# A change to a kernel

A Trainium2 kernel in Tile for eight cores. Each change is traced through the code before it is run; then its result is given, and at the end why.

## The inputs

From the reference program:

~~~python
kernel_name = 'mk_xattn_ffn_d1_seqx_r4_768578'
~~~

The reference program's inputs, by name, type and shape, before any split over the cores:

~~~text
x: bfloat16 [4, 512, 256]
ctx_1024: bfloat16 [4, 512, 256]
L0_xattn_Wq: bfloat16 [256, 256]
L0_xattn_bq: bfloat16 [256]
L0_xattn_Wk: bfloat16 [256, 256]
L0_xattn_bk: bfloat16 [256]
L0_xattn_Wv: bfloat16 [256, 256]
L0_xattn_bv: bfloat16 [256]
L0_xattn_Wo: bfloat16 [256, 256]
L0_xattn_bo: bfloat16 [256]
L0_ffn_norm_w: bfloat16 [256]
L0_ffn_wq: bfloat16 [256, 2048]
L0_ffn_keys: bfloat16 [8, 64, 2, 128]
L0_ffn_expert_down: bfloat16 [4096, 256]
L0_ffn_expert_up: bfloat16 [4096, 256]
~~~

## The kernel

This version passes the check below.

~~~python
import concourse.bass as bass
import concourse.tile as tile
from concourse import mybir
from concourse.masks import make_identity
dt = mybir.dt
A = mybir.AluOpType
AF = mybir.ActivationFunctionType
F32, F32R, BF16, F16, I32 = dt.float32, dt.float32r, dt.bfloat16, dt.float16, dt.int32
AX = mybir.AxisListType
EPS = 1e-5
SHIFT = 4.0
R8 = ("core_a", "core_b", "hbm")
def input_shard_spec():
    return {
        "x": (("core_a", "core_b"), "hbm", None),
        "ctx_1024": (("core_a", "core_b"), None, None),
        "L0_ffn_wq": (None, R8),
        "L0_ffn_keys": (R8, None, None, None),
        "L0_ffn_expert_down": (R8, None),
    }
def kernel(tc, ins, outs):
    nc = tc.nc
    with tc.sbuf_pool(name="cst", bufs=1) as cst, tc.sbuf_pool(name="wk", bufs=2) as wk, tc.psum_pool(
        name="ps", bufs=1
    ) as pp:
        with tc.manual_schedule():
            body(tc, ins, outs, cst, wk, pp)
def body(tc, ins, outs, cst, wk, pp):
    nc = tc.nc
    V, S, G, T = nc.vector, nc.scalar, nc.gpsimd, nc.tensor
    x_in = ins["x"][0]
    c_in = ins["ctx_1024"][0]
    GROUPS = [list(range(8))]
    def sb(name, shape, d=BF16, tag=None):
        return cst.tile(shape, d, name=name, **({"tag": tag} if tag else {}))
    def pbig(name="big"):
        return pp.tile([128, 1024], F32, name=name, tag="big", bufs=2)
    def pone(d=F32, n=512):
        return pp.tile([128, n], d, name="one", tag="one", bufs=3)
    def pacc(name):
        return pp.tile([128, 512], F32, name=name, tag="acc", bufs=1)
    xs = sb("xs", [128, 2, 256])
    cs = sb("cs", [128, 4, 256])
    w_k, w_q, w_v, w_o = (sb(n, [128, 2, 256]) for n in ("w_k", "w_q", "w_v", "w_o"))
    rows = sb("rows", [4, 256])
    borow = sb("borow", [1, 256])
    nwb = sb("nwb", [128, 256])
    wq2 = sb("wq2", [128, 2, 256])
    keys = sb("keys", [64, 256])
    dn = sb("dn", [128, 4, 256])
    up = sb("up", [128, 32, 256])
    def ld(eng, t, src):
        eng.dma_start(out=t, in_=src)
    def wsrc(n):
        return ins[n].rearrange("(k p) n -> p k n", p=128)
    ld(nc.sync, xs[:], x_in.rearrange("(n p) d -> p n d", p=128))
    ld(nc.scalar, w_q[:], wsrc("L0_xattn_Wq"))
    ld(nc.sync, cs[:], c_in.rearrange("(n p) d -> p n d", p=128))
    ld(nc.sync, w_k[:], wsrc("L0_xattn_Wk"))
    for i, n in enumerate(("L0_xattn_bq", "L0_xattn_bk", "L0_xattn_bv", "L0_ffn_norm_w")):
        ld(nc.sync, rows[i : i + 1, :], ins[n][:].unsqueeze(0))
    ld(nc.sync, w_v[:], wsrc("L0_xattn_Wv"))
    ld(nc.sync, keys[:], ins["L0_ffn_keys"].rearrange("h n p d -> (h n) (p d)"))
    ld(nc.sync, wq2[:], wsrc("L0_ffn_wq"))
    ld(nc.sync, w_o[:], wsrc("L0_xattn_Wo"))
    ld(nc.sync, borow[:], ins["L0_xattn_bo"][:].unsqueeze(0))
    ld(nc.sync, dn[:], ins["L0_ffn_expert_down"].rearrange("(a b) d -> b a d", b=128))
    ld(nc.sync, nwb[:], ins["L0_ffn_norm_w"][:].unsqueeze(0).broadcast_to([128, 256]))
    usrc = ins["L0_ffn_expert_up"].rearrange("(j p) d -> p j d", j=32)
    def load_up():
        for i in range(2):
            ld(nc.scalar, up[:, 16 * i : 16 * i + 16, :], usrc[:, 16 * i : 16 * i + 16, :])
    idb = sb("idb", [128, 128], BF16)
    make_identity(nc, idb[:])
    mhalf = sb("mhalf", [128, 2], F32)
    V.memset(mhalf[:], -0.5)
    nshift = sb("nshift", [128, 1], F32)
    V.memset(nshift[:], -SHIFT)
    m0 = sb("m0", [128, 8], F32)
    V.memset(m0[:], 1.0)
    ones32 = sb("ones32", [1, 128], F32)
    V.memset(ones32[:], 1.0)
    avg = sb("avg", [128, 128], BF16)
    V.memset(avg[:], -1.0 / 256)
    idf = sb("idf", [128, 128], F32)
    make_identity(nc, idf[:])
    zer = sb("zer", [128, 512], BF16)
    V.memset(zer[:], 0.0)
    def warm(k):
        ps = pone()
        for _ in range(k):
            T.matmul(ps[:], zer[:, 0:128], zer[:], start=True, stop=True)
    warm(6)
    xmv = sb("xmv", [128, 2, 2], F32)
    xve = sb("xve", [128, 2], F32)
    xrs = sb("xrs", [128, 2], F32)
    xT = sb("xT", [128, 2, 256])
    xps = pone(BF16, 1024)
    for n in range(2):
        for k in range(2):
            T.transpose(xps[:, 256 * k + 128 * n : 256 * k + 128 * n + 128], xs[:, n, 128 * k : 128 * k + 128], idb[:])
    for n in range(2):
        st = wk.tile([128, 6], F32, name="st")
        V.bn_stats(st[:], xs[:, n, :])
        V.bn_aggr(xmv[:, n, :], st[:])
        if n == 0:
            V.tensor_copy(xT[:].rearrange("p k t -> p (k t)"), xps[:, 0:512])
    V.tensor_scalar(xve[:], xmv[:, :, 1], EPS, None, A.add)
    G.tensor_tensor(xrs[:], xve[:], mhalf[:], A.pow)
    msk = sb("msk", [128, 8], F32)
    G.affine_select(out=m0[:], in_=m0[:], pattern=[[-16, 8]], compare_op=A.is_ge, fill=0.0, base=0, channel_multiplier=1)
    G.affine_select(out=msk[:], in_=m0[:], pattern=[[16, 8]], compare_op=A.is_ge, fill=0.0, base=15, channel_multiplier=-1)
    vaug = sb("vaug", [128, 4, 16, 17], F16)
    G.memset(vaug[:], 1.0)
    qp = pbig("qp")
    for i in range(3):
        for k in range(2):
            T.matmul(
                qp[:, 256 * i : 256 * i + 256],
                avg[:] if i == 0 else xT[:, k, 128 * (i - 1) : 128 * i],
                w_q[:, k, :],
                start=(k == 0),
                stop=(k == 1),
            )
    cT = sb("cT", [128, 2, 512])
    for k in range(2):
        ps = pone(BF16, 1024)
        for n in range(4):
            T.transpose(ps[:, 128 * n : 128 * n + 128], cs[:, n, 128 * k : 128 * k + 128], idb[:])
        S.copy(cT[:, k, :], ps[:, 0:512])
    bcol = sb("bcol", [128, 2, 4], F32)
    bps = pone(BF16, 1024)
    for g in range(2):
        T.transpose(bps[:, 4 * g : 4 * g + 4], rows[:, 128 * g : 128 * g + 128], idb[:4, :4])
    V.tensor_copy(bcol[:], bps[:, 0:8].rearrange("p (g f) -> p g f", g=2))
    kT = sb("kT", [128, 2, 512], F32R)
    qbd = sb("qbd", [128, 2, 2, 8, 128], F32R, tag="sh4")
    qT = sb("qT", [128, 2, 128], F32)
    xsum = sb("xsum", [128, 2], F32)
    wmean = sb("wmean", [128, 256], F32)
    qrow = wk.tile([128, 2, 256], F32, name="qrow", bufs=1)
    qts = []
    def kproj(g):
        ps = pone()
        for k in range(2):
            T.matmul(ps[:], w_k[:, k, 128 * g : 128 * g + 128], cT[:, k, :], start=(k == 0), stop=(k == 1))
        S.activation(kT[:, g, :], ps[:], AF.Identity, bias=bcol[:, g, 1:2])
    kproj(0)
    V.tensor_scalar(xsum[:], xmv[:, :, 0], 256.0, None, A.mult)
    V.tensor_copy(wmean[:], qp[:, 0:256])
    for n in range(2):
        V.scalar_tensor_tensor(
            qrow[:, n, :], wmean[:], xsum[:, n : n + 1], qp[:, 256 * n + 256 : 256 * n + 512], A.mult, A.add
        )
        V.tensor_scalar(qrow[:, n, :], qrow[:, n, :], xrs[:, n : n + 1], None, A.mult)
        ps = pone() if n == 0 else pacc("qt")
        qts.append(ps)
        for g in range(2):
            T.transpose(ps[:, 128 * g : 128 * g + 128], qrow[:, n, 128 * g : 128 * g + 128], idf[:])
        if n == 0:
            kproj(1)
    for g in range(2):
        V.scalar_tensor_tensor(
            qbd[:, 0, g],
            qts[0][:, 128 * g : 128 * g + 128].unsqueeze(1).broadcast_to([128, 8, 128]),
            bcol[:, g, 0:1],
            msk[:].unsqueeze(2).broadcast_to([128, 8, 128]),
            A.add,
            A.mult,
        )
    for g in range(2):
        V.tensor_scalar(qT[:, g, :], qts[1][:, 128 * g : 128 * g + 128], bcol[:, g, 0:1], None, A.add)
    def qbd1():
        for g in range(2):
            G.tensor_tensor(
                qbd[:, 1, g],
                qT[:, g, :].unsqueeze(1).broadcast_to([128, 8, 128]),
                msk[:].unsqueeze(2).broadcast_to([128, 8, 128]),
                A.mult,
            )
    iop = sb("iop", [128, 128, 4], BF16)
    iok = sb("iok", [128, 64], I32)
    Ps = {}
    ops = {}
    def block(b):
        n, g, kb = b // 8, b // 4 % 2, b % 4
        if b % 4 == 0:
            Ps[n, g] = wk.tile([128, 4, 8, 128], F16, name="P", bufs=4)
        ps = pbig()
        for hf in range(2):
            T.matmul(
                ps[:, 512 * hf : 512 * hf + 512],
                kT[:, g, 128 * kb : 128 * kb + 128],
                qbd[:, n, g, 4 * hf : 4 * hf + 4, :],
                start=True,
                stop=True,
            )
        S.activation(Ps[n, g][:, kb].rearrange("p h t -> p (h t)"), ps[:], AF.Exp, bias=nshift[:], scale=0.25)
    def pv(n, g):
        if g == 0:
            ops[n] = pacc("ops")
        for h in range(8):
            hh = 8 * g + h
            for kb in range(4):
                T.matmul(ops[n][:, 17 * hh : 17 * hh + 17], Ps[n, g][:, kb, h, :], vaug[:, kb, hh, :], start=(kb == 0), stop=(kb == 3))
    def values(n):
        ps = pone()
        for k in range(2):
            T.matmul(ps[:, 0:256], cT[:, k, 128 * n : 128 * n + 128], w_v[:, k, :], start=(k == 0), stop=(k == 1))
        V.tensor_copy(vaug[:, n, :, 0:16], ps[:, 0:256].rearrange("p (h d) -> p h d", h=16))
    wqT = sb("wqT", [128, 2, 2, 128])
    kyT = sb("kyT", [128, 2, 64])
    wpay = sb("wpay", [128, 2, 256])
    ew = sb("ew", [128, 8, 2, 2, 2, 64])
    def fold1():
        ps = pone(BF16, 1024)
        for p in range(2):
            for k in range(2):
                i = 2 * p + k
                T.transpose(ps[:, 128 * i : 128 * i + 128], wq2[:, k, 128 * p : 128 * p + 128], idb[:])
            T.transpose(ps[:, 512 + 64 * p : 576 + 64 * p], keys[:, 128 * p : 128 * p + 128], idb[:64, :64])
        V.tensor_copy(kyT[:].rearrange("d p n -> d (p n)"), ps[:, 512:640])
        V.tensor_copy(wqT[:].rearrange("d p k e -> d (p k e)"), ps[:, 0:512])
    def fold2():
        ps = pone()
        for k in range(2):
            for p in range(2):
                i = 2 * k + p
                T.matmul(ps[:, 64 * i : 64 * i + 64], wqT[:, p, k, :], kyT[:, p, :], start=True, stop=True)
        for k in range(2):
            sl = slice(128 * k, 128 * k + 128)
            V.tensor_scalar(wpay[:, 0, sl], ps[:, sl], bcol[:, k, 3:4], None, A.mult)
            V.scalar_tensor_tensor(wpay[:, 1, sl], ps[:, sl], bcol[:, k, 3:4], wpay[:, 0, sl], A.mult, A.subtract)
        dst = ew[:].rearrange("q r a k p n -> q r (a k p n)")
        src = wpay[:].rearrange("q a f -> q (a f)")
        with tc.collective(replica_groups=GROUPS, shared_outs=[dst], sems=1) as cc:
            (recv,) = cc.sems
            cc.remote_dma_broadcast_einops(dst, src, remote_sem=recv, repeat="R p f -> S p R f")
            cc.wait_inc(recv, 16, acquire=[dst])
    dpay = sb("dpay", [128, 2, 4, 128])
    ed = sb("ed", [128, 8, 2, 4, 128])
    def down():
        ps = pone(BF16, 1024)
        for k in range(2):
            for a in range(4):
                i = 4 * k + a
                T.transpose(ps[:, 128 * i : 128 * i + 128], dn[:, a, 128 * k : 128 * k + 128], idb[:])
        V.tensor_copy(dpay[:].rearrange("d k j p -> d (k j p)"), ps[:])
        dst = ed[:].rearrange("q r k j p -> q r (k j p)")
        src = dpay[:].rearrange("q k j p -> q (k j p)")
        with tc.collective(replica_groups=GROUPS, shared_outs=[dst], sems=1) as cc:
            (recv,) = cc.sems
            cc.remote_dma_broadcast_einops(dst, src, remote_sem=recv, repeat="R p f -> S p R f")
            cc.wait_inc(recv, 16, acquire=[dst])
    wo32 = sb("wo32", [128, 2, 257], F32)
    bo32 = sb("bo32", [1, 257], F32)
    xc = sb("xc", [128, 2, 256], F32)
    wm = sb("wm", [128, 2], F32)
    def prep_o():
        G.tensor_copy(wo32[:, :, 0:256], w_o[:])
        G.tensor_copy(bo32[:, 0:256], borow[:])
        V.tensor_reduce(wm[:], w_o[:], AX.X, A.add)
        V.tensor_reduce(bo32[:, 256:257], borow[:], AX.X, A.add)
        V.tensor_scalar(wo32[:, :, 256], wm[:], 1.0 / 256, None, A.mult)
        V.tensor_scalar(bo32[:, 256:257], bo32[:, 256:257], 1.0 / 256, None, A.mult)
        for n in range(2):
            G.tensor_tensor(xc[:, n, :], xs[:, n, :], xmv[:, n, 0:1].broadcast_to([128, 256]), A.subtract)
    xnTb = sb("xnTb", [128, 2, 256], BF16)
    yhT = sb("yhT", [128, 2, 2, 128])
    ylT = sb("ylT", [128, 2, 2, 128])
    comb = sb("comb", [128, 2], F32)
    wsc = sb("wsc", [128, 2], F32)
    s89 = sb("s89", [128, 1], F32)
    V.memset(s89[:], 1.0)
    for i in (32, 96):
        V.memset(s89[i : i + 32, :], 8.0 / 9)
    ones = sb("ones", [1, 128], BF16)
    V.memset(ones[:], 1.0)
    niota = sb("niota", [1, 4, 128], BF16)
    G.iota(niota[:], [[0, 4], [-1, 128]], base=0, channel_multiplier=0, allow_small_or_imprecise_dtypes=True)
    oT = sb("oT", [128, 2, 2, 128], F32)
    pks = {}
    decs = {}
    def chain(n):
        ov = ops[n][:, 0:272].rearrange("p (h e) -> p h e", e=17)
        rec = wk.tile([128, 16], F32, name="rec")
        V.reciprocal(rec[:], ov[:, :, 16])
        o = wk.tile([128, 256], F32, name="o")
        V.tensor_tensor(
            o[:].rearrange("p (h d) -> p h d", h=16), ov[:, :, 0:16], rec[:].unsqueeze(2).broadcast_to([128, 16, 16]), A.mult
        )
        ps = pone()
        for k in range(2):
            T.transpose(ps[:, 128 * k : 128 * k + 128], o[:, 128 * k : 128 * k + 128], idf[:])
        pa = pone()
        T.matmul(pa[:, 0:257], ones32[:], bo32[:], start=True, stop=False)
        yield
        for k in range(2):
            V.tensor_scalar(oT[:, n, k, :], ps[:, 128 * k : 128 * k + 128], bcol[:, k, 2:3], None, A.add)
        for k in range(2):
            T.matmul(pa[:, 0:257], oT[:, n, k, :], wo32[:, k, :], start=False, stop=(k == 1))
        yield
        y = wk.tile([128, 256], F32, name="y")
        V.scalar_tensor_tensor(y[:], pa[:, 0:256], pa[:, 256:257], xc[:, n, :], A.subtract, A.add)
        pt = pone()
        for k in range(2):
            T.transpose(pt[:, 128 * k : 128 * k + 128], y[:, 128 * k : 128 * k + 128], idf[:])
        yield
        ptv = pt[:, 0:256].rearrange("p (k t) -> p k t", k=2)
        V.tensor_copy(yhT[:, n], ptv)
        V.tensor_tensor(ylT[:, n], ptv, yhT[:, n], A.subtract)
        pk = pks[n] = wk.tile([128, 16, 64], F32, name="pk")
        sps = []
        for p in range(2):
            sp = pone()
            sps.append(sp)
            i = 0
            for t, hl in ((yhT, 0), (yhT, 1), (ylT, 0)):
                for k in range(2):
                    T.matmul(sp[:], t[:, n, k, :], ew[:, :, hl, k, p, :], start=(i == 0), stop=(i == 5))
                    i += 1
        st = wk.tile([128, 6], F32, name="st")
        V.bn_stats(st[:], y[:])
        mv = wk.tile([128, 2], F32, name="mv")
        V.bn_aggr(mv[:], st[:])
        rs = wk.tile([128, 1], F32, name="rs")
        V.tensor_scalar(rs[:], mv[:, 1:2], 1.0 + EPS, EPS * EPS, A.mult, A.add)
        G.tensor_tensor(comb[:, n : n + 1], rs[:], mhalf[:, 0:1], A.pow)
        G.tensor_tensor(wsc[:, n : n + 1], comb[:, n : n + 1], s89[:], A.mult)
        yn = wk.tile([128, 256], F32, name="yn")
        G.tensor_tensor(yn[:], y[:], comb[:, n : n + 1].broadcast_to([128, 256]), A.mult)
        yb = wk.tile([128, 256], BF16, name="yb")
        G.tensor_tensor(yb[:], yn[:], nwb[:], A.mult)
        yield
        for p in range(2):
            V.scalar_tensor_tensor(
                pk[:, 8 * p : 8 * p + 8, :].bitcast(I32),
                sps[p][:].rearrange("p (a b) -> p a b", b=64).bitcast(I32),
                -64,
                iok[:].unsqueeze(1).broadcast_to([128, 8, 64]),
                A.bitwise_and,
                A.bitwise_or,
            )
        yield
        pt = pone(BF16, 1024)
        for k in range(2):
            T.transpose(pt[:, 128 * k : 128 * k + 128], yb[:, 128 * k : 128 * k + 128], idb[:])
        S.copy(xnTb[:, :, 128 * n : 128 * n + 128], pt[:, 0:256].rearrange("p (k t) -> p k t", k=2))
        yield
    dTs = {}
    def route(n):
        pk = pks[n]
        v = wk.tile([128, 16, 16], F32, name="v")
        for i in range(16):
            V.max(v[:, i, 0:8], pk[:, i, :])
            pk2 = wk.tile([128, 64], F32, name="pk2", bufs=4)
            V.match_replace(pk2[:], v[:, i, 0:8], pk[:, i, :], -3.0e38)
            V.max(v[:, i, 8:16], pk2[:])
            yield
        v1 = v[:, 0:8, :]
        v2 = v[:, 8:16, :]
        i1 = wk.tile([128, 8, 16], I32, name="i1")
        V.tensor_scalar(i1[:], v1.bitcast(I32), 63, 6, A.bitwise_and, A.logical_shift_left)
        i2 = wk.tile([128, 8, 16], I32, name="i2")
        V.tensor_scalar(i2[:], v2.bitcast(I32), 63, None, A.bitwise_and)
        yield
        lb = wk.tile([128, 5, 8], F32, name="lb")
        for i, (a, b) in enumerate(((3, 3), (15, 0), (0, 15), (7, 1), (1, 7))):
            V.tensor_tensor(lb[:, i, :], v1[:, :, a], v2[:, :, b], A.add)
        c0 = wk.tile([128, 8], F32, name="c0")
        V.tensor_reduce(c0[:], lb[:].rearrange("p i h -> p h i"), AX.X, A.max)
        c1 = wk.tile([128, 8], F32, name="c1")
        V.tensor_scalar(c1[:], c0[:], 65.0 / 64, None, A.mult)
        c = wk.tile([128, 8], F32, name="c")
        V.scalar_tensor_tensor(c[:], c0[:], 63.0 / 64, c1[:], A.mult, A.min)
        u = wk.tile([128, 8, 16], F32, name="u")
        V.tensor_tensor(u[:], v1, c[:].unsqueeze(2).broadcast_to([128, 8, 16]), A.subtract)
        sm = wk.tile([128, 8, 62], F32, name="sm", bufs=1)
        ei = wk.tile([128, 8, 62], I32, name="ei", bufs=1)
        off = 0
        for a0, na, nb in ((0, 2, 16), (2, 2, 5), (4, 4, 3), (8, 8, 1)):
            sl = slice(off, off + na * nb)
            off += na * nb
            shp = [128, 8, na, nb]
            V.tensor_tensor(
                sm[:, :, sl].rearrange("p h (a b) -> p h a b", a=na),
                u[:, :, a0 : a0 + na].unsqueeze(3).broadcast_to(shp),
                v2[:, :, 0:nb].unsqueeze(2).broadcast_to(shp),
                A.add,
            )
            V.tensor_tensor(
                ei[:, :, sl].rearrange("p h (a b) -> p h a b", a=na),
                i1[:, :, a0 : a0 + na].unsqueeze(3).broadcast_to(shp),
                i2[:, :, 0:nb].unsqueeze(2).broadcast_to(shp),
                A.bitwise_or,
            )
            yield
        sp = wk.tile([128, 8, 62], F32, name="sp", bufs=1)
        V.scalar_tensor_tensor(
            sp[:].rearrange("p a b -> p (a b)").bitcast(I32),
            sm[:].rearrange("p a b -> p (a b)").bitcast(I32),
            -4096,
            ei[:].rearrange("p a b -> p (a b)"),
            A.bitwise_and,
            A.bitwise_or,
        )
        w = wk.tile([128, 8, 16], F32, name="w")
        for h in range(8):
            V.max(w[:, h, 0:8], sp[:, h, :])
            sp2 = wk.tile([128, 62], F32, name="sp2", bufs=4)
            V.match_replace(sp2[:], w[:, h, 0:8], sp[:, h, :], -3.0e38)
            V.max(w[:, h, 8:16], sp2[:])
            yield
        dec = decs[n] = wk.tile([128, 3, 128], BF16, name="dec")
        di = wk.tile([128, 2, 128], I32, name="di")
        wf = w[:].rearrange("p h k -> p (h k)")
        V.tensor_scalar(di[:, 0, :], wf.bitcast(I32), 127, None, A.bitwise_and)
        V.tensor_scalar(di[:, 1, :], wf.bitcast(I32), 0xF80, 7, A.bitwise_and, A.logical_shift_right)
        V.tensor_copy(dec[:, 0:2, :], di[:])
        ws = wk.tile([128, 8, 16], F32, name="ws")
        V.tensor_tensor(ws[:], w[:], c[:].unsqueeze(2).broadcast_to([128, 8, 16]), A.add)
        V.tensor_scalar(dec[:, 2, :], ws[:].rearrange("p h k -> p (h k)"), 0.0, wsc[:, n : n + 1], A.max, A.mult)
        ps = pone(BF16, 1024)
        dTs[n] = dT = wk.tile([128, 3, 128], BF16, name="dT")
        for i in range(3):
            T.transpose(ps[:, 128 * i : 128 * i + 128], dec[:, i, :], idb[:])
        V.tensor_copy(dT[:].rearrange("p a b -> p (a b)"), ps[:, 0:384])
    gel = sb("gel", [128, 256, 32], BF16, tag="sh4")
    hid = sb("hid", [128, 256, 32], BF16)
    def hidden():
        for j in range(0, 32, 4):
            ps = pbig("H")
            for i in range(4):
                for k in range(2):
                    T.matmul(ps[:, 256 * i : 256 * i + 256], ed[:, j // 4, k, i, :], xnTb[:, k, :], start=(k == 0), stop=(k == 1))
            S.activation(gel[:, :, j : j + 4].rearrange("p t j -> p j t"), ps[:].rearrange("p (j t) -> p j t", j=4), AF.Gelu)
            yield
    AB = {}
    def wrow(c):
        n, ts = c // 4, slice(32 * (c % 4), 32 * (c % 4) + 32)
        Boh = wk.tile([128, 8, 32, 4], BF16, name="Boh")
        V.tensor_tensor(Boh[:], iop[:, 0:32, :].unsqueeze(1).broadcast_to([128, 8, 32, 4]), col(n, ts, 1, 32), A.is_equal)
        Bw = wk.tile([128, 8, 32, 4], BF16, name="Bw", bufs=3)
        G.tensor_tensor(Bw[:], Boh[:], col(n, ts, 2, 32), A.mult)
        AB[c] = [None, Bw]
    def col(n, ts, i, m):
        return dTs[n][:, i, ts].rearrange("p (a b) -> p a b", b=4).unsqueeze(2).broadcast_to([128, 8, m, 4])
    def onehot_dve(c):
        n, ts = c // 4, slice(32 * (c % 4), 32 * (c % 4) + 32)
        Aoh = wk.tile([128, 8, 128, 4], BF16, name="Aoh", tag="P", bufs=4)
        V.tensor_tensor(Aoh[:], iop[:].unsqueeze(1).broadcast_to([128, 8, 128, 4]), col(n, ts, 0, 128), A.is_equal)
        AB[c][0] = lambda t: Aoh[:, t // 4, :, t % 4]
    def onehot_act(c):
        n, t0 = c // 4, 32 * (c % 4)
        Aoh = wk.tile([128, 32, 128], BF16, name="Aoh", tag="P", bufs=4)
        AB[c][0] = lambda t: Aoh[:, t, :]
        for i in range(0, 32, 8):
            ps = pbig("pq")
            for f in range(2):
                t = t0 + i + 4 * f
                sl = ps[:, 512 * f : 512 * f + 512]
                T.matmul(sl, decs[n][:, 0, :], idb[:, t : t + 4].unsqueeze(2).broadcast_to([128, 4, 128]), start=True, stop=False)
                T.matmul(sl, ones[:], niota[:], start=False, stop=True)
            S.activation(Aoh[:, i : i + 8, :].rearrange("p t q -> p (t q)"), ps[:], AF.Derivative_Erf, scale=16.0)
    def gates(c, mul=V):
        Aoh, Bw = AB[c]
        gps = pbig("G")
        for t in range(32):
            T.matmul(gps[:, 32 * t : 32 * t + 32], Aoh(t), Bw[:, t // 4, :, t % 4], start=True, stop=True)
        gs = wk.tile([128, 32, 32], BF16, name="gs")
        S.copy(gs[:].rearrange("p t j -> p (t j)"), gps[:])
        mul.tensor_tensor(hid[:, 32 * c : 32 * c + 32, :], gs[:], gel[:, 32 * c : 32 * c + 32, :], A.mult)
    accs = {}
    def residual(n):
        acc = accs[n] = pacc("acc")
        T.matmul(acc[:, 0:256], idb[:], xs[:, n, :], start=True, stop=False)
        T.matmul(acc[:, 0:256], ones32[:], bo32[:, 0:256], start=False, stop=False)
        for k in range(2):
            T.matmul(acc[:, 0:256], oT[:, n, k, :], wo32[:, k, 0:256], start=False, stop=False)
    def finish(n):
        acc = accs[n]
        for j in range(32):
            T.matmul(acc[:, 0:256], hid[:, 128 * n : 128 * n + 128, j], up[:, j, :], start=False, stop=(j == 31))
        fin = wk.tile([128, 256], BF16, name="fin")
        S.copy(fin[:], acc[:, 0:256])
        every = sb(f"every{n}", [128, 8, 256])
        with tc.collective(replica_groups=GROUPS, shared_outs=[every[:]], sems=1) as cc:
            (recv,) = cc.sems
            cc.remote_dma_broadcast_einops(every[:], fin[:], remote_sem=recv, repeat="R p f -> S p R f")
            cc.wait_inc(recv, 16, acquire=[every[:]])
        dst = outs[0].rearrange("b s d -> (b s) d").rearrange("(r n p) d -> n p r d", r=8, n=2)
        nc.sync.dma_start(out=dst[n], in_=every[:])
    def adv(g, k=1):
        for _ in range(k):
            next(g, None)
    G.iota(iop[:], [[1, 128], [0, 4]], base=0, channel_multiplier=0, allow_small_or_imprecise_dtypes=True)
    G.iota(iok[:], [[1, 64]], base=0, channel_multiplier=0)
    block(0)
    block(1)
    fold1()
    fold2()
    values(0)
    values(1)
    block(2)
    values(2)
    values(3)
    prep_o()
    qbd1()
    block(3)
    down()
    block(4)
    block(5)
    pv(0, 0)
    for b in range(6, 10):
        block(b)
    load_up()
    pv(0, 1)
    c0, c1 = chain(0), chain(1)
    adv(c0)
    block(10)
    adv(c0)
    adv(c0)
    block(11)
    adv(c0)
    block(12)
    block(13)
    adv(c0)
    pv(1, 0)
    r0, r1 = route(0), route(1)
    adv(r0, 4)
    block(14)
    block(15)
    adv(r0, 4)
    adv(c0)
    pv(1, 1)
    adv(c1)
    adv(r0, 2)
    adv(c1)
    adv(r0, 3)
    adv(c1)
    adv(r0, 2)
    adv(c1)
    adv(r0, 4)
    adv(c1)
    adv(r0, 1)
    adv(c1)
    hg = hidden()
    adv(hg, 5)
    adv(r0, 100)
    adv(hg, 3)
    for c in range(4):
        wrow(c)
    onehot_dve(0)
    onehot_act(1)
    gates(0)
    onehot_dve(2)
    adv(r1, 4)
    gates(1, G)
    onehot_act(3)
    gates(2, G)
    gates(3, G)
    adv(r1, 6)
    residual(0)
    finish(0)
    residual(1)
    adv(r1, 100)
    for c in range(4, 8):
        wrow(c)
        if c == 4:
            onehot_dve(4)
    onehot_dve(6)
    onehot_act(5)
    gates(4)
    gates(5)
    onehot_act(7)
    gates(6)
    gates(7)
    finish(1)
~~~

## The check

Each version is built for the chip and then run in the instruction-level simulator with its race detector on. The run must end, and the outputs must be finite and agree with the reference within bounds. A version can fail by a data race, a semaphore race, a deadlock, NaN or inf, wrong values, a read of memory that it has not written, or a refusal by the build. The simulator fills memory that was never written with NaN and refuses most reads of bytes that still belong to an earlier tile. Tile gives a tile its slot at its first write; tiles of one tag take their slots in the order in which the code first writes them, while other ready work may be reordered; a deadlock over slots is found when the kernel is built.

## Change 1, to the kernel above

~~~diff
--- before.py
+++ after.py
@@ -70,6 +70,8 @@
     def load_up():
         for i in range(2):
             ld(nc.scalar, up[:, 16 * i : 16 * i + 16, :], usrc[:, 16 * i : 16 * i + 16, :])
+    zer = sb("zer", [128, 512], BF16)
+    V.memset(zer[:], 0.0)
     idb = sb("idb", [128, 128], BF16)
     make_identity(nc, idb[:])
     mhalf = sb("mhalf", [128, 2], F32)
@@ -84,13 +86,11 @@
     V.memset(avg[:], -1.0 / 256)
     idf = sb("idf", [128, 128], F32)
     make_identity(nc, idf[:])
-    zer = sb("zer", [128, 512], BF16)
-    V.memset(zer[:], 0.0)
     def warm(k):
         ps = pone()
         for _ in range(k):
             T.matmul(ps[:], zer[:, 0:128], zer[:], start=True, stop=True)
-    warm(6)
+    warm(4)
     xmv = sb("xmv", [128, 2, 2], F32)
     xve = sb("xve", [128, 2], F32)
     xrs = sb("xrs", [128, 2], F32)
@@ -122,7 +122,7 @@
                 start=(k == 0),
                 stop=(k == 1),
             )
-    cT = sb("cT", [128, 2, 512])
+    cT = sb("cT", [128, 2, 512], tag="ev0")
     for k in range(2):
         ps = pone(BF16, 1024)
         for n in range(4):
@@ -133,45 +133,49 @@
     for g in range(2):
         T.transpose(bps[:, 4 * g : 4 * g + 4], rows[:, 128 * g : 128 * g + 128], idb[:4, :4])
     V.tensor_copy(bcol[:], bps[:, 0:8].rearrange("p (g f) -> p g f", g=2))
-    kT = sb("kT", [128, 2, 512], F32R)
+    kT = sb("kT", [128, 2, 512], F32R, tag="ev1")
     qbd = sb("qbd", [128, 2, 2, 8, 128], F32R, tag="sh4")
     qT = sb("qT", [128, 2, 128], F32)
     xsum = sb("xsum", [128, 2], F32)
     wmean = sb("wmean", [128, 256], F32)
     qrow = wk.tile([128, 2, 256], F32, name="qrow", bufs=1)
-    qts = []
     def kproj(g):
         ps = pone()
         for k in range(2):
             T.matmul(ps[:], w_k[:, k, 128 * g : 128 * g + 128], cT[:, k, :], start=(k == 0), stop=(k == 1))
         S.activation(kT[:, g, :], ps[:], AF.Identity, bias=bcol[:, g, 1:2])
     kproj(0)
+    bqm = sb("bqm", [128, 2, 8], F32)
+    for g in range(2):
+        G.tensor_tensor(bqm[:, g, :], msk[:], bcol[:, g, 0:1].broadcast_to([128, 8]), A.mult)
     V.tensor_scalar(xsum[:], xmv[:, :, 0], 256.0, None, A.mult)
     V.tensor_copy(wmean[:], qp[:, 0:256])
-    for n in range(2):
+    def qnorm(n):
         V.scalar_tensor_tensor(
             qrow[:, n, :], wmean[:], xsum[:, n : n + 1], qp[:, 256 * n + 256 : 256 * n + 512], A.mult, A.add
         )
         V.tensor_scalar(qrow[:, n, :], qrow[:, n, :], xrs[:, n : n + 1], None, A.mult)
         ps = pone() if n == 0 else pacc("qt")
-        qts.append(ps)
         for g in range(2):
             T.transpose(ps[:, 128 * g : 128 * g + 128], qrow[:, n, 128 * g : 128 * g + 128], idf[:])
-        if n == 0:
-            kproj(1)
+        return ps
+    qt0 = qnorm(0)
     for g in range(2):
         V.scalar_tensor_tensor(
-            qbd[:, 0, g],
-            qts[0][:, 128 * g : 128 * g + 128].unsqueeze(1).broadcast_to([128, 8, 128]),
+            qbd[:, 0, g, 0:4],
+            qt0[:, 128 * g : 128 * g + 128].unsqueeze(1).broadcast_to([128, 4, 128]),
             bcol[:, g, 0:1],
-            msk[:].unsqueeze(2).broadcast_to([128, 8, 128]),
+            msk[:, 0:4].unsqueeze(2).broadcast_to([128, 4, 128]),
             A.add,
             A.mult,
         )
-    for g in range(2):
-        V.tensor_scalar(qT[:, g, :], qts[1][:, 128 * g : 128 * g + 128], bcol[:, g, 0:1], None, A.add)
+        for h in range(4, 8):
+            S.activation(qbd[:, 0, g, h], qt0[:, 128 * g : 128 * g + 128], AF.Identity, bias=bqm[:, g, h : h + 1], scale=msk[:, h : h + 1])
+    kproj(1)
     def qbd1():
+        qt1 = qnorm(1)
         for g in range(2):
+            V.tensor_scalar(qT[:, g, :], qt1[:, 128 * g : 128 * g + 128], bcol[:, g, 0:1], None, A.add)
             G.tensor_tensor(
                 qbd[:, 1, g],
                 qT[:, g, :].unsqueeze(1).broadcast_to([128, 8, 128]),
@@ -211,7 +215,7 @@
     wqT = sb("wqT", [128, 2, 2, 128])
     kyT = sb("kyT", [128, 2, 64])
     wpay = sb("wpay", [128, 2, 256])
-    ew = sb("ew", [128, 8, 2, 2, 2, 64])
+    ew = sb("ew", [128, 8, 2, 2, 2, 64], tag="sh7")
     def fold1():
         ps = pone(BF16, 1024)
         for p in range(2):
@@ -274,10 +278,9 @@
     V.memset(s89[:], 1.0)
     for i in (32, 96):
         V.memset(s89[i : i + 32, :], 8.0 / 9)
-    ones = sb("ones", [1, 128], BF16)
-    V.memset(ones[:], 1.0)
-    niota = sb("niota", [1, 4, 128], BF16)
-    G.iota(niota[:], [[0, 4], [-1, 128]], base=0, channel_multiplier=0, allow_small_or_imprecise_dtypes=True)
+    pq33 = sb("pq33", [33, 32, 128])
+    d33 = sb("d33", [33, 4, 128])
+    V.memset(d33[32:33], 1.0)
     oT = sb("oT", [128, 2, 2, 128], F32)
     pks = {}
     decs = {}
@@ -426,7 +429,7 @@
             T.transpose(ps[:, 128 * i : 128 * i + 128], dec[:, i, :], idb[:])
         V.tensor_copy(dT[:].rearrange("p a b -> p (a b)"), ps[:, 0:384])
     gel = sb("gel", [128, 256, 32], BF16, tag="sh4")
-    hid = sb("hid", [128, 256, 32], BF16)
+    hid = sb("hid", [128, 256, 32], BF16, tag="sh7")
     def hidden():
         for j in range(0, 32, 4):
             ps = pbig("H")
@@ -436,12 +439,12 @@
             S.activation(gel[:, :, j : j + 4].rearrange("p t j -> p j t"), ps[:].rearrange("p (j t) -> p j t", j=4), AF.Gelu)
             yield
     AB = {}
-    def wrow(c):
+    def wrow(c, mul=G):
         n, ts = c // 4, slice(32 * (c % 4), 32 * (c % 4) + 32)
         Boh = wk.tile([128, 8, 32, 4], BF16, name="Boh")
         V.tensor_tensor(Boh[:], iop[:, 0:32, :].unsqueeze(1).broadcast_to([128, 8, 32, 4]), col(n, ts, 1, 32), A.is_equal)
-        Bw = wk.tile([128, 8, 32, 4], BF16, name="Bw", bufs=3)
-        G.tensor_tensor(Bw[:], Boh[:], col(n, ts, 2, 32), A.mult)
+        Bw = wk.tile([128, 8, 32, 4], BF16, name="Bw", bufs=4)
+        mul.tensor_tensor(Bw[:], Boh[:], col(n, ts, 2, 32), A.mult)
         AB[c] = [None, Bw]
     def col(n, ts, i, m):
         return dTs[n][:, i, ts].rearrange("p (a b) -> p a b", b=4).unsqueeze(2).broadcast_to([128, 8, m, 4])
@@ -454,14 +457,15 @@
         n, t0 = c // 4, 32 * (c % 4)
         Aoh = wk.tile([128, 32, 128], BF16, name="Aoh", tag="P", bufs=4)
         AB[c][0] = lambda t: Aoh[:, t, :]
+        d = d33[:, 2 * n + t0 // 64, :]
+        S.copy(d[0:32], decs[n][t0 : t0 + 32, 0, :])
         for i in range(0, 32, 8):
             ps = pbig("pq")
             for f in range(2):
-                t = t0 + i + 4 * f
-                sl = ps[:, 512 * f : 512 * f + 512]
-                T.matmul(sl, decs[n][:, 0, :], idb[:, t : t + 4].unsqueeze(2).broadcast_to([128, 4, 128]), start=True, stop=False)
-                T.matmul(sl, ones[:], niota[:], start=False, stop=True)
+                t = i + 4 * f
+                T.matmul(ps[:, 512 * f : 512 * f + 512], d, pq33[:, t : t + 4, :], start=True, stop=True)
             S.activation(Aoh[:, i : i + 8, :].rearrange("p t q -> p (t q)"), ps[:], AF.Derivative_Erf, scale=16.0)
+            yield
     def gates(c, mul=V):
         Aoh, Bw = AB[c]
         gps = pbig("G")
@@ -483,7 +487,7 @@
             T.matmul(acc[:, 0:256], hid[:, 128 * n : 128 * n + 128, j], up[:, j, :], start=False, stop=(j == 31))
         fin = wk.tile([128, 256], BF16, name="fin")
         S.copy(fin[:], acc[:, 0:256])
-        every = sb(f"every{n}", [128, 8, 256])
+        every = sb(f"every{n}", [128, 8, 256], tag=f"ev{n}")
         with tc.collective(replica_groups=GROUPS, shared_outs=[every[:]], sems=1) as cc:
             (recv,) = cc.sems
             cc.remote_dma_broadcast_einops(every[:], fin[:], remote_sem=recv, repeat="R p f -> S p R f")
@@ -496,41 +500,42 @@
     G.iota(iop[:], [[1, 128], [0, 4]], base=0, channel_multiplier=0, allow_small_or_imprecise_dtypes=True)
     G.iota(iok[:], [[1, 64]], base=0, channel_multiplier=0)
     block(0)
+    fold1()
     block(1)
-    fold1()
     fold2()
+    block(2)
+    qbd1()
     values(0)
     values(1)
-    block(2)
+    block(3)
     values(2)
     values(3)
+    block(4)
     prep_o()
-    qbd1()
-    block(3)
     down()
-    block(4)
     block(5)
     pv(0, 0)
-    for b in range(6, 10):
-        block(b)
+    block(6)
+    block(7)
+    block(8)
+    block(9)
     load_up()
+    G.tensor_copy(pq33[0:32], idb[0:32, 0:32].unsqueeze(2).broadcast_to([32, 32, 128]))
+    G.iota(pq33[32:33], [[0, 32], [-1, 128]], base=0, channel_multiplier=0, allow_small_or_imprecise_dtypes=True)
     pv(0, 1)
     c0, c1 = chain(0), chain(1)
-    adv(c0)
+    adv(c0, 4)
     block(10)
-    adv(c0)
-    adv(c0)
     block(11)
     adv(c0)
     block(12)
     block(13)
-    adv(c0)
     pv(1, 0)
     r0, r1 = route(0), route(1)
     adv(r0, 4)
     block(14)
     block(15)
-    adv(r0, 4)
+    adv(r0, 7)
     adv(c0)
     pv(1, 1)
     adv(c1)
@@ -548,31 +553,43 @@
     adv(hg, 5)
     adv(r0, 100)
     adv(hg, 3)
-    for c in range(4):
-        wrow(c)
+    wrow(0)
     onehot_dve(0)
-    onehot_act(1)
+    wrow(1)
+    a1 = onehot_act(1)
+    adv(a1, 2)
     gates(0)
+    adv(a1, 9)
+    wrow(2)
     onehot_dve(2)
-    adv(r1, 4)
+    wrow(3)
+    a3 = onehot_act(3)
+    adv(r1, 1)
     gates(1, G)
-    onehot_act(3)
+    adv(a3, 2)
     gates(2, G)
+    adv(a3, 9)
     gates(3, G)
-    adv(r1, 6)
+    adv(r1, 16)
     residual(0)
     finish(0)
     residual(1)
     adv(r1, 100)
-    for c in range(4, 8):
-        wrow(c)
-        if c == 4:
-            onehot_dve(4)
+    wrow(4)
+    onehot_dve(4)
+    wrow(5, V)
+    a5 = onehot_act(5)
+    adv(a5, 3)
+    wrow(6)
+    gates(4)
+    adv(a5, 9)
     onehot_dve(6)
-    onehot_act(5)
-    gates(4)
+    wrow(7, V)
+    a7 = onehot_act(7)
+    adv(a7, 2)
     gates(5)
-    onehot_act(7)
+    adv(a7, 2)
     gates(6)
+    adv(a7, 9)
     gates(7)
     finish(1)
~~~

### Trace

1. The hunks in order.
 - `zer` and its memset move up, and `warm(6)` becomes `warm(4)`.
 - `cT` takes tag `ev0` and `kT` takes tag `ev1`, later shared with `every0` and `every1`.
 - `bqm` [128,2,8] F32 is new. The loop over n becomes `qnorm(n)`, with n=0 called at once and n=1 moved into `qbd1()`. Heads 4 to 7 of `qbd[:,0]` go to ScalarE.
 - `ew` and `hid` share tag `sh7`.
 - `ones` and `niota` give way to `pq33` [33,32,128] and `d33` [33,4,128].
 - `onehot_act` becomes a generator with one K=33 matmul per bank. `Bw` gets bufs=4, and `wrow` gets `mul`.
 - The main order changes: `fold1()` goes between blocks 0 and 1, `fold2()` after block 1, `qbd1()` after block 2. The route, onehot and gate calls are interleaved anew.

2. `zer` and `warm`. The memset still precedes the matmuls that read `zer`. The warm PSUM tile is never read, so four or six matmuls give the same results.

3. Tag `ev0`. `cT` is 2048 bytes per partition and `every0` is 4096. The last readers of `cT` are `kproj(1)` and `values(3)`. Could a peer write `every0` while `cT` is still read? A peer reaches `finish(0)` only after it has received this core's `dpay`. The transposes of `down()` follow `values(3)` on TensorE, where the Trainium skill's TensorE page has matmuls complete in program order. `dpay` is copied from those transposes, so it leaves after the reads of `cT`.

4. Tag `ev1`. `kT` is 4096 bytes and is last read by block(15). A peer's `every1` follows its `every0` exchange in the code. This core's part of that exchange comes after `hidden()`, whose `gel` takes the `sh4` slot of `qbd`, itself read up to block(15). The inside of `tc.collective` is not printed, but `shared_outs` names the tile, and the printed data chain points the same way.

5. Heads 4 to 7. ScalarE computes `scale*in + bias` = msk·qt0 + msk·bq, which equals the VectorE form (qt0 + bq)·msk. `bqm` is written by GpSimd from `msk` and `bcol`, both in SBUF, so no PSUM operand reaches GpSimd. Both are written earlier.

6. Tag `big`, bufs=2: who holds which slot? `qp = pbig("qp")` is the first `big` tile: slot 0. block(0) takes slot 1. block(1) is the third tile; if it needs slot 0, it must wait for the release of `qp`. The readers of `qp` are `V.tensor_copy(wmean[:], qp[:, 0:256])`, `qnorm(0)` on columns 256:512 and `qnorm(1)` on 512:768. Before the change all three came before block(0). Now the third is in `qbd1()`, after block(2).

7. Does that close a cycle? TensorE code order: block(0), the transposes of `fold1`, block(1), the matmuls of `fold2`, block(2), the transposes of `qnorm(1)`. VectorE code order: the copies of `fold1`, the `wpay` operations of `fold2`, then `V.scalar_tensor_tensor(qrow[:, n, :], wmean[:], ..., qp[...])` for n=1.
 - If block(1) needs slot 0, its first matmul waits for that read of `qp`.
 - On VectorE the read stands behind `V.tensor_scalar(wpay[:, 0, sl], ps[:, sl], ...)`.
 - That operation needs the `fold2` matmuls, which stand behind block(1) on TensorE.
 If block(1) must have that slot, the cycle is closed in code order. `fold1` alone would not close it, since its transposes precede block(1).

8. Can a reorder break it? The n=1 read needs only `wmean`, `xsum`, `qp` and `qrow`, all ready, so a scheduler free to hoist it above `fold2` would release `qp`. The body, however, runs under `with tc.manual_schedule():`. The name points to the written order, but its code is not printed. In the kernel before the change, the `qp`, `acc` and `one` reuses traced here have the old tile's readers earlier in the code, so it gives no evidence of hoisting.

9. The `acc` tag, bufs=1. `qt1` is written and read in `qbd1()`, before `pv(0,0)`. `ops[0]` is read by the first stage of `chain(0)` before `pv(1,0)`, so this reuse is in order.

10. The `one` tag, bufs=3, in `adv(c0, 4)`. `ps` and `pa` are read in stages 2 and 3, and `pt` is read in stage 4 before the two `sp` tiles are written. At most three are live. Stage 5 reads both `sps` after block(11), with no `pone` in between.

11. `pq33` and `d33`. Rows 0 to 31 hold delta(k,t) and row 32 holds -q. `d33[32:33]` is 1.0 and `d[0:32]` is the dec slice. The sum is dec[t0+t, m] - q, as before. The index `2 * n + t0 // 64` gives 0, 1, 2, 3 for c = 1, 3, 5, 7. Start partitions 0, 32 and 96 are quadrant starts, and all 33 rows are written before the first matmul.

12. The generators. `onehot_act` has four yields, and its first `next` sets `AB[c][0]` after `wrow(c)` made the list. Before `gates(1)` a1 is advanced 2+9; a3 gets 2+9, a5 3+9 and a7 2+2+9, so all finish. Tag `P` keeps the order 0 to 7 in four slots: tile 4 follows `gates(0)`, tile 5 `gates(1)`, tile 6 `gates(2)` and tile 7 `gates(3)`.

13. `sh7` and space. `ew` is last read in stage 4 of `chain(1)`, before `gates(0)` first writes `hid`. Additions are 8192 + 1024 + 64 + 2048 bytes. Sharing saves 8192 + 2048 + 4096, and 1280 more go with `ones` and `niota`, so usage shrinks.

14. Weighing. Values, shapes and space hold up. The outstanding risk is slot 0 of `big`: if block(1) waits for `qp`, the last read of `qp` is queued behind `fold2`, which is queued behind block(1). Such a cycle would be met at build time, ahead of any simulated access. The doubt is whether the scheduler may lift the `qp` read over `fold2` despite `manual_schedule`. A deadlock is the likelier outcome.

Verdict before the run: it deadlocks (chance of passing: 36 in 100).

### Result

The version passed the check.

## Why change 1 passed

A near version was refused by the build:

~~~text
ValueError: Not enough space for pool "wk" with 86.625 kb per partition, max_allocated=0 in MemoryType.SB. There was 77.1875 kb per partition left
Pool allocated at kernel.py:31
~~~

From that version to this one:

~~~diff
--- before.py
+++ after.py
@@ -123,5 +123,5 @@
                 stop=(k == 1),
             )
-    cT = sb("cT", [128, 2, 512])
+    cT = sb("cT", [128, 2, 512], tag="ev0")
     for k in range(2):
         ps = pone(BF16, 1024)
@@ -134,5 +134,5 @@
         T.transpose(bps[:, 4 * g : 4 * g + 4], rows[:, 128 * g : 128 * g + 128], idb[:4, :4])
     V.tensor_copy(bcol[:], bps[:, 0:8].rearrange("p (g f) -> p g f", g=2))
-    kT = sb("kT", [128, 2, 512], F32R)
+    kT = sb("kT", [128, 2, 512], F32R, tag="ev1")
     qbd = sb("qbd", [128, 2, 2, 8, 128], F32R, tag="sh4")
     qT = sb("qT", [128, 2, 128], F32)
@@ -216,5 +216,5 @@
     kyT = sb("kyT", [128, 2, 64])
     wpay = sb("wpay", [128, 2, 256])
-    ew = sb("ew", [128, 8, 2, 2, 2, 64])
+    ew = sb("ew", [128, 8, 2, 2, 2, 64], tag="sh7")
     def fold1():
         ps = pone(BF16, 1024)
@@ -430,5 +430,5 @@
         V.tensor_copy(dT[:].rearrange("p a b -> p (a b)"), ps[:, 0:384])
     gel = sb("gel", [128, 256, 32], BF16, tag="sh4")
-    hid = sb("hid", [128, 256, 32], BF16)
+    hid = sb("hid", [128, 256, 32], BF16, tag="sh7")
     def hidden():
         for j in range(0, 32, 4):
@@ -488,5 +488,5 @@
         fin = wk.tile([128, 256], BF16, name="fin")
         S.copy(fin[:], acc[:, 0:256])
-        every = sb(f"every{n}", [128, 8, 256])
+        every = sb(f"every{n}", [128, 8, 256], tag=f"ev{n}")
         with tc.collective(replica_groups=GROUPS, shared_outs=[every[:]], sems=1) as cc:
             (recv,) = cc.sems
~~~

The easiest place to break is SBUF space, and the tags close it. The near version, without them, was refused: `wk` asked 86.625 kb with 77.1875 kb left, 9.4375 short.

Per partition the change adds 8192 bytes for `pq33`, 1024 for `d33`, 64 for `bqm` and 2048 for the fourth `Bw`. Dropping `ones` and `niota` returns 1280, so the net growth is 10048 bytes (9.8125 KiB).

The tags return more: `ev0` saves 2048, `ev1` 4096, and `sh7` 8192, because `ew` lies in the slot of `hid`. That is 14336 bytes (14 KiB), which leaves 4.5625 KiB free. Slot sharing at the largest tile of a tag is a rule of the language; the shortage is from the message.

The other risk is slot 0 of `big`. `qp` holds it until its last read, which is now in `qbd1()`. That read writes `qrow` and needs only `wmean`, `xsum` and `qp`; none of them comes from block(1) or `fold2()`. block(1) does not need that slot: a tile takes any free slot of its tag, and block(0)'s is free once its Exp has read the tile. The pass agrees with it.

On a chip. No chip run of this version is shown, and a pass in the simulator leaves that open.

The trace in hindsight. Step 14 went wrong. Step 7 lists the waits and says only that the cycle closes in code order if block(1) must have the slot of `qp`. The error was to take that for granted in the weighing: block(0)'s slot comes free after its Exp, and block(1) can take it. Step 8 found that the read "needs only `wmean`, `xsum`, `qp` and `qrow`, all ready", then rightly set that aside under `manual_schedule`. That block(0)'s tile is read only by its own Exp was visible before the run.

Step 4 is also weak. It orders a peer's `every1` behind its `every0` exchange, but gives only the order in the code for it. A peer's `every1` takes only `wpay` and `dpay` from this core, and neither depends on block(15), so the printed data chain does not point the way that step says. The likely guard for the shared slots is the ready signal that a collective's peers wait for; its code is not printed. Step 3 leans on code order on TensorE, which `manual_schedule` keeps.

Step 13's numbers are right: 11328 bytes added, 15616 saved.

To carry over. When a tile's last read moves behind later users of its tag, check whether another slot of the tag comes free, and whether that read truly depends, by data, slot or the order that `manual_schedule` fixes, on the work that waits for the slot; if the read does not, code order alone makes no deadlock in Tile. When buffers are added near the space limit, add up what the shared tags return.
